# A change to a kernel

A Trainium2 kernel in raw Bass. Each change is traced through the code before it is run; then its result is given, and at the end why.

## The inputs

From the reference program:

~~~python
kernel_name = 'mk_audio_tower_d2_tok_audfeat512_r4_ba1c73'
~~~

The reference program's inputs, by name, type and shape:

~~~text
x: float32 [32, 750, 64]
L0_tok_W: float32 [1024, 128]
L0_tok_b: float32 [128]
L0_tok_gamma: float32 [128]
L0_tok_beta: float32 [128]
L0_attn_A_log: float32 [128, 16]
L0_attn_ln_gamma: float32 [128]
L0_attn_ln_beta: float32 [128]
L0_attn_delta_W: float32 [128, 1]
L0_attn_delta_b: float32 [1]
L0_attn_B_W: float32 [128, 2048]
L0_attn_B_b: float32 [2048]
L0_attn_C_W: float32 [128, 2048]
L0_attn_C_b: float32 [2048]
L0_attn_D_W: float32 [128, 128]
L0_attn_D_b: float32 [128]
L0_attn_D_scale: float32 [128]
L0_attn_key_W: float32 [128, 64]
L0_attn_key_b: float32 [64]
L0_attn_recall_W: float32 [64, 128]
L0_attn_recall_b: float32 [128]
L0_attn_gate_W: float32 [128, 1]
L0_attn_gate_b: float32 [1]
L0_attn_M: float32 [64, 64]
L0_ffn_w_gating: float32 [128, 6]
L0_ffn_gamma: float32 [128]
L0_ffn_w1: float32 [6, 128, 512]
L0_ffn_w2: float32 [6, 512, 128]
L1_attn_qkv_w: float32 [384, 128]
L1_attn_qkv_b: float32 [384]
L1_attn_rpb: float32 [16, 13]
L1_attn_proj_w: float32 [128, 128]
L1_attn_proj_b: float32 [128]
L1_ffn_router_w: float32 [11, 128]
L1_ffn_W1: float32 [6, 128, 341]
L1_ffn_b1: float32 [6, 341]
L1_ffn_W2: float32 [6, 341, 128]
L1_ffn_b2: float32 [6, 128]
~~~

## The kernel

This version passes the check below. Parts that the changes do not touch are left out, as marked.

~~~python
import math
from contextlib import ExitStack
import concourse.bass as bass
from concourse import mybir
def audio_tower(nc, t, out):
    f32 = mybir.dt.float32
    f32r = mybir.dt.float32r
    ALU = mybir.AluOpType
    ACT = mybir.ActivationFunctionType
    AX = mybir.AxisListType.X
    B, L, D = out.shape
    CB = 4
    NCH = B // CB
    NP = NCH // 2
    CT = CB * L
    TOK = B * L
    G = L + 1
    NS = 16
# ... lines 19 to 24 left out
    K = 7
# ... lines 26 to 30 left out
    NTILE = (TOK + NE * (TS - 1)) // TS
    NTILE += NTILE % 2
    NTHR = -(-TOK // TS)
    SCALE = float(D // HEADS) ** -0.5
    EPS = 1e-5
    HB = 2
    NH = NCH // HB
    names = [("tok_b", 1), ("ln_gamma", 1), ("ln_beta", 1), ("D_b", 1), ("D_scale", 1),
             ("recall_b", 1), ("ffn_gamma", 1), ("qkv_b", 3), ("A_log", NS), ("B_b", NS),
             ("C_b", NS), ("b1", 2 * NE), ("delta_b", 1), ("gate_b", 1)]
# ... lines 41 to 45 left out
    with ctx:
# ... lines 47 to 50 left out
        xfm = sb("xfm", [128, TOK])
        xnfm = sb("xnfm", [128, TOK])
# ... lines 53 to 55 left out
        ident = sb("ident", [128, 128])
# ... lines 57 to 61 left out
        unused = sb("unused", [128, 2])
# ... lines 63 to 74 left out
        A_pos = sb("A_pos", [128, NS])
        A_inj = sb("A_inj", [128, NS])
        A_half = sb("A_half", [128, NS])
        A_neg = sb("A_neg", [128, NS])
# ... lines 79 to 81 left out
        R_COLS = 10 * TOK + 1
        R = sb("R", [128, R_COLS])
# ... lines 84 to 101 left out
        def bank(b, parts=128, n=CT):
            return psum[0:parts, b, 0:n]
        def bank_tm(b):
            return psum[0:L, b, 0:CB * D].rearrange("p (j d) -> p j d", j=CB)
        wload = sem("wload")
        stage_done = sem("stage_done")
# ... lines 108 to 113 left out
        N_PREP = 9 * 16
        def wait_apart(eng, s, value):
            eng.wait_ge(s, value)
            eng.sem_inc(apart, 1)
        class Tally:
            def __init__(self, eng, s):
                self.eng, self.sem, self.base, self.n = eng, s, 0, 0
            def add(self, ins):
                self.n += 1
                return ins.then_inc(self.sem, 1)
            def wait(self, apart=False):
                (wait_apart(self.eng, self.sem, self.base + self.n) if apart
                 else self.eng.wait_ge(self.sem, self.base + self.n))
            def loop(self, trips, per):
                start = self.base + self.n
                with self.eng.Fori(0, trips) as i:
                    self.base, self.n = start + i * per, 0
                    yield i
                    assert self.n == per, (self.n, per)
# ... lines 133 to 139 stand in the diff
            return tile[:, bass.ds(c * CB, CB), :]
        def col(name, k=0):
            return cols[:, at[name] + k:at[name] + k + 1]
        class Norm:
            def __init__(self, tag, n):
                self.n = n
                self.var_ready = sem(tag + "_var_ready")
                self.rstd_ready = sem(tag + "_rstd_ready")
                self.xs_ready = sem(tag + "_xs_ready")
                self.xs1_ready = sem(tag + "_xs1_ready")
                self.xT_ready = sem(tag + "_xT_ready")
                self.xT_free = sem(tag + "_xT_free")
        def norm_stats(dve, nm, step, src, u, two=False):
            for j in range(CB):
                step.add(dve.bn_stats(stat[:, u, j, :], src[:, j, :]))
# ... lines 155 to 177 left out
        def norm_apply(dve, nm, u, c, two=False):
# ... lines 179 to 181 left out
            for j in range(CB):
                ins = dve.tensor_scalar(xs[:, u, j, :], H[:, bass.ds(c * CB + j, 1), :].rearrange("p a d -> p (a d)"),
                                        mv[:, u, j, 0:1], rstd[:, u, j:j + 1], ALU.subtract, ALU.mult)
            ins.then_inc(nm.xs_ready, 1)
        def norm_second(act, nm, u, c, keep=None):
            wait_apart(act, nm.xs_ready, c + 1)
            if keep is None:
                wait_apart(act, nm.xT_ready, nm.n * (c + 1))
            for j in range(CB):
                dst = xs1[:, u, j, :]
                if keep is not None:
                    dst = keep[:, bass.ds(c * CB + j, 1), :].rearrange("p a d -> p (a d)")
                ins = act.activation(dst, xs[:, u, j, :], ACT.Identity, scale=rstd2[:, u, j:j + 1], bias=0.0)
            ins.then_inc(nm.xs1_ready, 1)
        def norm_transposes(pe, nm, u, c, banks):
            for w in range(nm.n):
# ... lines 198 to 203 left out
                for j in range(CB):
                    ins = pe.transpose(psum[:, b, j * L:(j + 1) * L], (xs1 if w else xs)[:, u, j, :], ident[0:L, 0:L])
                ins.then_inc(nm.xT_ready, 1)
        def norm_copies(act, nm, u, c, banks, scale=None, bias=None, dst=xfm, hi=None):
            for w in range(nm.n):
                wait_apart(act, nm.xT_ready, 2 * nm.n + nm.n * c + w + 1)
                b = banks[w if nm.n == 2 else u]
                if w == 0:
                    if nm.n == 1 and hi is not None:
                        act.activation(fm(hi, c), bank(b), ACT.Copy)
                    ins = act.activation(dst[:, u] if dst is lgx else fm(dst, c), bank(b), ACT.Copy)
                else:
                    act.activation(fm(hi, c), bank(b), ACT.Identity, scale=scale, bias=bias)
                    ins = act.activation(fm(xnfm, c), bank(b), ACT.Identity, scale=scale, bias=bias)
# ... lines 218 to 221 left out
        y_fm = take(2, CT)
# ... lines 223 to 225 left out
        zeros_ready, fill_done = sem("zeros_ready"), sem("fill_done")
        nA = Norm("a", 2)
# ... lines 228 to 238 left out
        bufB = take(2, TOK)
        bufC = take(2, TOK)
        th = take(2, TOK)
        ea = take(TOK)
        ra = take(2, TOK)
        dl = take(1 + TOK)
        wBC = sb("wBC", [128, 2, 2, D])
        NPAIR = NS // 2
        split_hi = sb("split_hi", [128, NE * FF], f32r)
        split_lo = sb("split_lo", [128, NE * FF], f32r)
        w_hi, w_lo = (x[:, 0:8 * D].rearrange("p (s u k d) -> p s u k d", s=2, u=2, k=2) for x in (split_hi, split_lo))
        v1_hi, v1_lo = (x[:, :].rearrange("p (e f) -> p e f", e=NE) for x in (split_hi, split_lo))
        xn_hi = sb("xn_hi", [128, TOK], f32r)
        xn_lo = sb("xn_lo", [128, TOK], f32r)
        w_hi_ready, w_split, x_split = sem("w_hi_ready"), sem("w_split"), sem("x_split")
        part = sb("part", [128, 2, NH])
        mean = sb("mean", [128, 2])
        skip_b = sb("skip_b", [128, 1])
        delta_mm, delta_act, delta_read = sem("delta_mm"), sem("delta_act"), sem("delta_read")
        wBC_ready = sem("wBC_ready")
        bc_mm = sem("bc_mm")
        bc_free = sem("bc_free")
        Y_zero, Y_added = sem("Y_zero"), sem("Y_added")
        th_ready, ea_ready, ra_ready = sem("th_ready"), sem("ea_ready"), sem("ra_ready")
        th_free, ea_free, ra_free = sem("th_free"), sem("ea_free"), sem("ra_free")
# ... lines 264 to 268 left out
        sig = take(2, CT)
        cF = take(2, CT)
        lgx = take(2, CT)
# ... lines 272 to 292 left out
        before = take(L, parts=L)
# ... lines 294 to 329 left out
        W_COLS = 3 * D + D + K * OH + K * D + OH + CT + NE * FF + 3 * NE * D + NE + D + NE + NE * D
# ... lines 331 to 337 left out
        posc = take(CT, parts=K)
# ... lines 339 to 347 left out
        qkv = take(2, 3, CT)
        prod = take(K, CT)
        S_fm = take(CT, parts=OH)
        P_tm = take(2, CB, OH, parts=L)
        P_fm = take(2, CT, parts=OH)
        pv = take(2, CT)
        pv_t = take(2, CT)
# ... lines 355 to 365 left out
        fh = take(3, FT, CT)
        facc = take(CT)
        ftmp = take(2, CT)
# ... lines 369 to 396 left out
        NF = len(FFN)
        block = ctx.enter_context(nc.Block())
        @block.sync
        def _(sp):
            sp.dma_start(w_emb, t["w_emb"]).then_inc(w_emb_ready, 16)
            for u in range(2):
                sp.dma_start(xg[:, u], t["xg"][u]).then_inc(xg_ready[u], 16)
            sp.dma_start(cols[:, :], t["cols"]).then_inc(cols_ready, 16)
            sp.dma_start(ident[:, :], t["ident"]).then_inc(wload, 16)
            sp.dma_start(rows[:, :, :], t["rows"]).then_inc(wload, 16)
            sp.dma_start(wprep[:, 0:3, :], t["w_full"]).then_inc(wload, 16)
            sp.dma_start(wprep[0:64, 3, :], t["key_WT"]).then_inc(wload, 16)
            sp.dma_start(wprep[0:64, 4, 0:64], t["M_T"]).then_inc(wload, 16)
            sp.dma_start(wprep[0:64, 5, :], t["recall_W"]).then_inc(wload, 16)
# ... lines 411 to 426 stand in the diff
                sp.dma_start(dst, t[name]).then_inc(w12_ready, 16)
            for dst, name in ((w_qkv, "w_qkv"), (w_proj, "w_proj"), (sel, "sel"), (spread, "spread"),
                              (rpb_w, "rpb_w"), (posc, "posc")):
                sp.dma_start(dst, t[name]).then_inc(wE_ready, 16)
            for dst, name in ((v1, "v1"), (v2, "v2"), (v2b, "v2b"), (b1b, "b1b"), (b2, "b2"), (pw, "pw"),
                              (pwb, "pwb")):
                sp.dma_start(dst, t[name]).then_inc(wF_ready, 16)
            sp.wait_ge(scat_done, 16 * B)
            with sp.Fori(0, NTILE // 2) as i:
                for u in range(2):
                    sp.wait_ge(xT_mm, i * 2 + u + 1)
                    sp.dma_start(xt[:, u], x_sorted[bass.ds((i * 2 + u) * TS, TS)]).then_inc(xt_ready[u], 16)
            with sp.Fori(0, NP) as i:
                for u in range(2):
                    sp.wait_ge(out_ready, i * 2 + u + 1)
                    sp.dma_start(out[bass.ds((i * 2 + u) * CB, CB)].rearrange("b l d -> l b d"), fo[:, u])\
                        .then_inc(out_done[u], 16)
            for u in range(2):
                sp.wait_ge(out_done[u], 16 * (NP + 1))
        @block.gpsimd
        def _(pool):
# ... lines 448 to 452 left out
            pool.dma_start(x_sorted.rearrange("(p a) d -> p (a d)", p=128), zeros).then_inc(fill_done, 16)
# ... lines 454 to 460 left out
            def rstd_stream(i):
                for u in range(2):
                    wait_apart(pool, nA.var_ready, i * 2 + u + 1)
                    norm_pool(pool, nA, step, u, i * 2 + u, nA.rstd_ready, True)
            def split_x(i):
                for u in range(2):
                    c = i * 2 + u
                    wait_apart(pool, nA.xT_free, 2 + 2 * c + 2)
                    pool.tensor_tensor(fm(xn_lo, c), fm(xnfm, c), fm(xn_hi, c).bitcast(f32), ALU.subtract)\
                        .then_inc(x_split, 1)
            before_0 = step.n
            rstd_embed(0)
            rstd_stream(0)
            for i in step.loop(NP - 1, step.n - before_0):
                rstd_embed(i + 1)
# ... lines 476 to 483 stand in the diff
                wait_apart(pool, prod_ready, n + 1)
                pool.dma_start(Y[:, :], bufC[:, u], accum_op=ALU.add, max_dma_last_dim=TOK // 2 * 4)\
                    .then_inc(Y_added, 16)
                pool.wait_ge(Y_added, 16 * n + 16)
            with pool.Fori(0, NPAIR - 1) as i:
                for u in range(2):
                    add_state(i * 2 + u, u)
            stage_end(pool, 2)
            for i in step.loop(NP, 0):
                for u in range(2):
                    wait_apart(pool, nC.var_ready, i * 2 + u + 1)
                    norm_pool(pool, nC, step, u, i * 2 + u, nC.rstd_ready, True)
            stage_end(pool, 3)
            pool.wait_ge(slot_ready, 1)
            for b in range(B):
                pool.indirect_dma_start(x_sorted, bass.IndirectOffsetOnAxis(ap=slot[:, b:b + 1], axis=0),
                                        XN[:, b, :], None).then_inc(scat_done, 16)
            with pool.Fori(0, NTILE // 2) as i:
                for u in range(2):
                    wait_apart(pool, ot_ready, i * 2 + u + 3)
                    pool.dma_start(y_sorted[bass.ds((i * 2 + u) * TS, TS)], ot[:, u]).then_inc(ot_stored[u], 16)
            for u in range(2):
                pool.wait_ge(ot_stored[u], 16 * (NTILE // 2))
            stage_end(pool, 4)
            def gather(c):
                if c >= 2:
                    pool.wait_ge(og_ready[c % 2], 16 * CB * (c // 2))
                for b in range(c * CB, (c + 1) * CB):
                    pool.indirect_dma_start(OG[:, b, :], None, y_sorted,
                                            bass.IndirectOffsetOnAxis(ap=slot[:, b:b + 1], axis=0))\
# ... lines 514 to 528 left out
            step.add(pool.memset(euler, math.e))
# ... lines 530 to 565 left out
            for i in step.loop(NP - 2, 2 * (step.n - before_1)):
                for u in range(2):
                    pool_chunk(i * 2 + 2 + u, u)
            pool_chunk(NCH - 2, 0)
            pool_chunk(NCH - 1, 1, nxt=False)
            pool_chunk(NCH, 0, att=False)
            stage_end(pool, 5)
        @block.scalar
        def _(act):
            act.wait_ge(cols_ready, 16)
            act.activation(A_pos[:, :], cols[:, at["A_log"]:at["A_log"] + NS], ACT.Exp).then_inc(prep_act, 1)
            act.sem_inc(y_fm_ready, 2)
            act.sem_inc(nA.xT_free, 2)
            def load_table(func, k):
                act.activation(unused[:, k:k + 1], ident[:, 0:1], func)
            def bias_copy(i):
                for u in range(2):
                    act.wait_ge(y_mm, i * 2 + u + 3)
# ... lines 584 to 619 stand in the diff
                tanh(i * 2 + 1, 1)
                exp_plus(i * 2 + 1, 1)
# ... lines 622 to 632 stand in the diff
                        wait_apart(act, bc_mm, n * 2 * NH + h + 1)
                        act.activation(group(bufB, u, h), psum[:, h * HB:(h + 1) * HB, 0:CT], ACT.Silu,
                                       bias=cols[:, bass.ds(n + at["B_b"], 1)], scale=1.0,
                                       accum_out=part[:, u, h:h + 1]).then_inc(bc_free, 1)
                    if not first:
                        act.wait_ge(Y_added, 16 * n - 16)
                    for h in range(NH):
# ... lines 640 to 649 stand in the diff
                    weights_hi(i * 2 + s + 2, s)
                    silus(i * 2 + s + 1)
            decays(NPAIR - 1)
            silus(NPAIR - 1)
            stage_end(act, 2)
            act.sem_inc(nC.xT_free, 2)
            def gates(i):
                for u in range(2):
                    act.wait_ge(hm_mm, i * 2 + u + 1)
                    act.wait_ge(hm_free, i * 2 + u + 1)
                    act.activation(sig[:, u], bank(2 + u), ACT.Sigmoid, bias=col("gate_b"), scale=1.0)\
                        .then_inc(sig_ready, 1)
            def logits_in(i):
                for u in range(2):
                    norm_second(act, nC, u, i * 2 + u, XN)
# ... lines 665 to 667 left out
            act.sem_inc(nC.xs1_ready, 2)
            gates(0)
            gates(1)
            with act.Fori(1, NP - 1) as i:
                gates(i + 1)
                logits_in(i - 1)
            logits_in(NP - 2)
            logits_in(NP - 1)
            stage_end(act, 3)
            act.wait_ge(rt_a, 1)
            act.activation(ex, lg, ACT.Exp).then_inc(rt_b, 1)
            act.sem_inc(hid_ready, 2)
            act.sem_inc(ot_ready, 2)
# ... lines 681 to 684 left out
            def rows_out(t, u, stored=None):
# ... lines 686 to 688 left out
                act.activation(ot[:, u], psum[:, 6 + u, 0:D], ACT.Copy).then_inc(ot_ready, 1)
# ... lines 690 to 694 left out
            with act.Fori(2, NTILE // 2) as i:
# ... lines 696 to 700 left out
            stage_end(act, 4)
            act.sem_inc(nE.xT_free, 2)
            act.mul(qb, col("qkv_b"), SCALE).then_inc(qb_ready, 1)
            act.wait_ge(qb_ready, 1)
            norm_copies(act, nE, 0, 0, (7, 7))
            act.sem_inc(nF.xT_free, 2)
            act.sem_inc(f_free, 2)
            def gelus(f, lo, hi):
                for layer, e, j in FFN[lo:hi]:
                    if layer == 1:
# ... lines 711 to 714 left out
                        act.activation(fh[0:kk, e % 3, j], bank(j % 2 if e % 2 == 0 else (j + 1) % 2, kk), ACT.Gelu,
                                       bias=col("b1", 2 * e + j) if j < 2 else b1b[:, e:e + 1], scale=1.0)\
                            .then_inc(f_free, 1)
            def act_chunk(c, u, att=True, ffn=True, nxt=True):
                f = c - 1
                if att:
                    for k, b in enumerate((6, 7, 3)):
                        act.wait_ge(qkv_mm, c * 3 + k + 1)
                        act.activation(qkv[:, u, k], bank(b), ACT.Identity,
                                       bias=qb if k == 0 else col("qkv_b", k),
                                       scale=SCALE if k == 0 else 1.0).then_inc(qkv_ready, 1)
                if ffn:
                    gelus(f, 0, 9)
                else:
                    act.wait_ge(wF_ready, 7 * 16)
                    act.activation(v1_hi[:, :, :], v1, ACT.Copy).then_inc(v1_hi_ready, 1)
                if att:
                    act.wait_ge(S_mm, c + 1)
                    act.activation(S_fm, bank(3, OH), ACT.Copy).then_inc(S_ready, 1)
                    load_table(ACT.Exp, 0)
                    act.wait_ge(sub_done, c + 1)
                    act.activation(P_tm[:, u], P_tm[:, u], ACT.Exp).then_inc(exp_done, 1)
                    if ffn:
                        load_table(ACT.Gelu, 1)
                if ffn:
                    gelus(f, 9, 17)
                if att:
                    act.wait_ge(PT_ready, c + 1)
                    act.activation(P_fm[:, u], bank(3, OH), ACT.Copy).then_inc(P_fm_ready, 1)
# ... lines 744 to 751 left out
            with act.Fori(1, NP - 1) as i:
                for u in range(2):
                    act_chunk(i * 2 + u, u)
            act_chunk(NCH - 2, 0)
            act_chunk(NCH - 1, 1, nxt=False)
            act_chunk(NCH, 0, att=False)
            stage_end(act, 5)
        @block.vector
        def _(dve):
            step = Tally(dve, dve_step)
            dve.wait_ge(wload, N_PREP)
            dve.wait_ge(cols_ready, 16)
            step.add(dve.tensor_tensor(w_D[:, :], wprep[:, 0, :], rows[:, 3, :], ALU.mult))
            step.add(dve.tensor_tensor(skip_b[:, 0:1], col("D_b"), col("D_scale"), ALU.mult))
            dve.wait_ge(prep_act, 1)
            step.add(dve.tensor_scalar(A_c[:, :], A_pos[:, :], 1e-4, None, ALU.is_gt))
            step.wait()
            step.add(dve.scalar_tensor_tensor(A_inj[:, :], A_pos[:, :], -1e-12, A_c[:, :], ALU.add, ALU.mult))
# ... lines 770 to 772 left out
            step.add(dve.tensor_scalar(A_half[:, :], A_inj[:, :], 0.5, None, ALU.mult))
            step.add(dve.tensor_scalar(A_neg[:, :], A_inj[:, :], -1.0, None, ALU.mult))
# ... lines 775 to 781 left out
            dve.tensor_tensor(mem_b[:, :], psum[:, 7, D:D + 1], col("recall_b"), ALU.add).then_inc(prep_read, 1)
# ... lines 783 to 794 left out
            def embed_norm(i):
                for u in range(2):
                    c = i * 2 + u
                    src = bank_tm(2 + u)
                    dve.wait_ge(nA0[1], c + 1)
                    for j in range(CB):
                        ins = dve.tensor_scalar(yn[:, u, j, :], src[:, j, :], mv0[:, u, j, 0:1], rstd0[:, u, j:j + 1],
                                                ALU.subtract, ALU.mult)
                    ins.then_inc(yT_free, 1)
                    dve.wait_ge(yT_free, 2 + c + 1)
                    step.add(dve.tensor_tensor(yn[:, u], yn[:, u], row(0), ALU.mult))
                    step.wait()
                    step.add(dve.tensor_tensor(seqs(H, c), yn[:, u], row(1), ALU.add))
                    step.wait(True)
                    norm_stats(dve, nA, step, seqs(H, c), u, True)
            def stream_norm(i):
# ... lines 811 to 821 stand in the diff
            embed_stats(0)
            embed_norm(0)
            before_1 = step.n
# ... lines 825 to 830 stand in the diff
                delta_arg(i)
                embed_norm(i + 2)
# ... lines 833 to 841 stand in the diff
            dve.sem_inc(B_free, 2)
            def injection(n, u):
                dve.wait_ge(th_ready, n + 1)
                dve.wait_ge(ea_ready, n + 1)
                dve.scalar_tensor_tensor(th[:, u], ea, 1.0, th[:, u], ALU.add, ALU.mult).then_inc(ea_free, 1)
            def decay(n, u):
                dve.wait_ge(ra_ready, n + 1)
# ... lines 849 to 858 stand in the diff
                step.wait()
                step.add(dve.tensor_scalar(mean[:, u:u + 1], mean[:, u:u + 1], 1.0 / TOK, None, ALU.mult))
                step.wait()
                dve.scalar_tensor_tensor(bufB[:, u], bufB[:, u], mean[:, u:u + 1], th[:, u],
                                         ALU.subtract, ALU.mult).then_inc(th_free, 1)
            def recur(n, u):
                dve.wait_ge(th_free, 2 + n + 1)
                dve.tensor_tensor_scan(bufB[:, u], ra[:, u], bufB[:, u], 0.0, ALU.mult, ALU.add).then_inc(ra_free, 1)
            def read_out(n, u):
                dve.wait_ge(ra_free, 2 + n + 1)
                dve.wait_ge(bc_free, NH + (n * 2 + 2) * NH)
                step.add(dve.scalar_tensor_tensor(bufC[:, u], bufB[:, u], A_c[:, bass.ds(n, 1)], bufC[:, u],
                                                  ALU.mult, ALU.mult))
                step.wait()
                dve.sem_inc(B_free, 1)
                dve.sem_inc(prod_ready, 1)
            def pair(i, s, more=True, weights=True):
                n = i * 2
                drive(n, 0)
                recur(n, 0)
                read_out(n, 0)
                if weights:
                    weights_lo(i + 1, s)
                drive(n + 1, 1)
                recur(n + 1, 1)
                if more:
                    injection(n + 2, 0)
                    decay(n + 2, 0)
                read_out(n + 1, 1)
# ... lines 888 to 900 stand in the diff
            pair(NPAIR - 1, 0, False, False)
            dve.wait_ge(Y_added, 16 * (NS - 2))
            for h in range(NH):
                dve.wait_ge(skip_mm, h + 1)
                y3 = Y[:, h * HB * CT:(h + 1) * HB * CT].rearrange("p (s n) -> p s n", s=HB)
                dve.scalar_tensor_tensor(y3, psum[:, h * HB:(h + 1) * HB, 0:CT], skip_b[:, 0:1], y3, ALU.add, ALU.add)
            stage_end(dve, 2)
            dve.sem_inc(hm_free, 2)
            dve.sem_inc(cT_free, 2)
            dve.sem_inc(lg_free, 2)
            def memory_read(i):
                for u in range(2):
                    c = i * 2 + u
                    dve.wait_ge(sig_ready, c + 1)
                    dve.wait_ge(cT_ready, c + 1)
                    step.add(dve.scalar_tensor_tensor(cF[:, u], bank(u), mem_b[:, 0:1], sig[:, u], ALU.add, ALU.mult))
                    step.wait()
                    dve.sem_inc(hm_free, 1)
                    dve.tensor_tensor(cF[:, u], cF[:, u], fm(Y, c), ALU.add).then_inc(cF_ready, 1)
            def onto_stream(i):
                for u in range(2):
# ... lines 922 to 925 left out
                    dve.sem_inc(cT_free, 1)
# ... lines 927 to 931 left out
            def logits_tm(i):
                for u in range(2):
                    c = i * 2 + u
                    dve.wait_ge(lg_mm, c + 3)
                    dve.tensor_copy(lg[:, bass.ds(c * CB, CB), :],
# ... lines 937 to 944 left out
            for i in step.loop(NP - 2, step.n - before_1):
# ... lines 946 to 949 left out
            logits_tm(NP - 2)
            normed(NP - 1)
            logits_tm(NP - 1)
            stage_end(dve, 3)
# ... lines 954 to 960 left out
            dve.tensor_tensor(lg, lg, per_e(r1), ALU.subtract).then_inc(rt_a, 1)
# ... lines 962 to 971 left out
            tt(cand, ex, cand, ALU.subtract)
# ... lines 973 to 1001 left out
            tt(start, start, n_tiles, ALU.subtract)
# ... lines 1003 to 1014 left out
            def tile_in(t, u):
                dve.wait_ge(h_mm, t + 1)
                dve.wait_ge(xT_mm, t + 3)
                dve.tensor_scalar(xeT[:, u], psum[:, u, 0:TS], col("ffn_gamma"), None, ALU.mult).then_inc(xeT_ready, 1)
# ... lines 1019 to 1024 left out
            with dve.Fori(1, NTILE // 2) as i:
# ... lines 1026 to 1030 left out
            stage_end(dve, 4)
            def first_experts(c, u):
                dve.wait_ge(og_ready[u], 8 * CB * (c - u) + 16 * CB)
                g = gate[:, bass.ds(c * CB, CB)].rearrange("p (j o) -> p j o", o=1).to_broadcast([L, CB, D])
# ... lines 1035 to 1042 left out
            dve.sem_inc(fo_free, 2)
            dve.sem_inc(facc_add, 2)
            for u in range(2):
                dve.sem_inc(out_done[u], 16)
# ... lines 1047 to 1075 left out
            def weigh_experts(f, lo, hi):
                for layer, e, j in FFN[lo:hi]:
                    if (layer, j) == (2, FT - 1):
# ... lines 1079 to 1081 left out
                        dve.tensor_tensor(ftmp[:, e % 2].rearrange("p (j l) -> p j l", j=CB),
                                          bank((2, 4)[e % 2]).rearrange("p (j l) -> p j l", j=CB), w, ALU.mult)\
# ... lines 1084 to 1088 left out
            def dve_chunk(c, u, turn, att=True, ffn=True, out=True, nxt=True):
                f = c - 1
                if ffn:
# ... lines 1092 to 1094 left out
                    dve.tensor_scalar(zz[0], zz[0], s1[0], None, ALU.subtract).then_inc(rt_max, 1)
# ... lines 1096 to 1108 left out
                if not ffn:
                    dve.wait_ge(v1_hi_ready, 1)
                    dve.tensor_tensor(v1_lo[:, :, :], v1, v1_hi[:, :, :].bitcast(f32), ALU.subtract).then_inc(v1_split, 1)
# ... lines 1112 to 1130 left out
                if att:
# ... lines 1132 to 1136 left out
                    dve.tensor_tensor(p4, s4, per_head(mx[:, u]), ALU.subtract).then_inc(sub_done, 1)
# ... lines 1138 to 1159 left out
                if att:
                    for o in range(K):
# ... lines 1162 to 1165 left out
                        for dst, a, b in windowed(u, o, bank(6 + o % 2), 2, dst_t):
# ... lines 1167 to 1183 left out
                if att:
                    dve.wait_ge(nF.xT_free, c + 3)
                    dve.tensor_tensor(fm(xn_lo, c), fm(xnfm, c), fm(xn_hi, c).bitcast(f32), ALU.subtract)\
# ... lines 1187 to 1194 left out
            for i in step.loop(NP - 2, 2 * (step.n - before_1)):
                for u in range(2):
                    dve_chunk(i * 2 + 2 + u, u, i + 1)
            dve_chunk(NCH - 2, 0, NP - 1)
            dve_chunk(NCH - 1, 1, NP - 1, nxt=False)
            dve_chunk(NCH, 0, NP, att=False)
            store_chunk(NCH - 1, 1, NP - 1)
            stage_end(dve, 5)
        @block.tensor
        def _(pe):
            pe.sem_inc(y_mm, 2)
            pe.sem_inc(yT_ready, 2)
            pe.sem_inc(nA.xT_ready, 4)
            pe.sem_inc(yT_free, 2)
            def embed(i):
                for u in range(2):
# ... lines 1211 to 1214 left out
                    for n in range(8):
                        j, h = n // 2, n % 2
                        ins = pe.matmul(bank(u).rearrange("p (b l) -> p b l", b=CB), w_emb[:, j, h, :],
                                        x4[:, j, :, h:h + L], start=(n == 0), stop=(n == 7))
                    ins.then_inc(y_mm, 1)
            def to_tm(i):
                for u in range(2):
# ... lines 1222 to 1224 left out
                    for j in range(CB):
                        ins = pe.transpose(bank_tm(2 + u)[:, j, :], y_fm[:, u, j * L:(j + 1) * L], ident[:, :])
# ... lines 1227 to 1230 left out
            def delta(i):
                for u in range(2):
                    c = i * 2 + u
                    pe.wait_ge(nA.xT_free, 2 + 2 * c + 2)
                    pe.wait_ge(delta_read, c + 1)
                    pe.matmul(bank(6 + u), wprep[:, 1, :], fm(xnfm, c), start=True, stop=True).then_inc(delta_mm, 1)
            pe.sem_inc(delta_read, 2)
            pe.wait_ge(w_emb_ready, 16)
            embed(0)
            pe.wait_ge(wload, N_PREP)
            to_tm(0)
            pe.matmul(psum[0:64, 7, 0:D], wprep[0:64, 4, 0:64], wprep[0:64, 5, :], start=True, stop=True)\
                .then_inc(prep_mm, 1)
            pe.wait_ge(prep_cp, 1)
            pe.matmul(psum[:, 7, 0:D], wprep[0:64, 3, :], MR[:, :], start=True, stop=True)
            pe.matmul(psum[:, 7, D:D + 1], MR[:, :], keyb[:, :], start=True, stop=True).then_inc(prep_mm, 1)
            pe.wait_ge(prep_read, 1)
            embed(1)
            with pe.Fori(1, NP - 1) as i:
                to_tm(i)
                embed(i + 1)
                to_fm(nA, i - 1, (4, 5))
                delta(i - 1)
            to_tm(NP - 1)
            to_fm(nA, NP - 2, (4, 5))
# ... lines 1256 to 1269 stand in the diff
                                pe.matmul(bank(c), w_hi[:, s, u, k, :], xn_lo[:, a:b], start=True, stop=False)
# ... lines 1271 to 1277 stand in the diff
            for c in range(NCH):
                pe.matmul(bank(c), w_D[:, :], xfm[:, c * CT:(c + 1) * CT], start=True, stop=False)
            for u in range(2):
                pe.wait_ge(prod_ready, NS - 1 + u)
                for c in range(NCH):
                    ins = pe.matmul(bank(c), ident[:, :], bufC[:, u, c * CT:(c + 1) * CT], start=False, stop=(u == 1))
                    if u == 1 and c % HB == HB - 1:
                        ins.then_inc(skip_mm, 1)
            stage_end(pe, 2)
            pe.sem_inc(cT_ready, 2)
            pe.sem_inc(nC.xT_ready, 2)
            def read_memory(i):
                for u in range(2):
                    c = i * 2 + u
                    pe.wait_ge(hm_free, c + 1)
                    pe.matmul(bank(u), w_mem[:, :], fm(Y, c), start=True, stop=True)
                    pe.matmul(bank(2 + u), wprep[:, 2, :], fm(Y, c), start=True, stop=True).then_inc(hm_mm, 1)
            def memory_tm(i):
                for u in range(2):
# ... lines 1297 to 1299 left out
                    for j in range(CB):
                        ins = pe.transpose(bank_tm(4 + u)[:, j, :], cF[:, u, j * L:(j + 1) * L], ident[:, :])
# ... lines 1302 to 1311 left out
            pe.sem_inc(lg_mm, 2)
# ... lines 1313 to 1315 left out
            with pe.Fori(1, NP - 1) as i:
# ... lines 1317 to 1320 left out
            memory_tm(NP - 1)
            to_fm(nC, NP - 2, (6, 7))
            logits(NP - 2)
            to_fm(nC, NP - 1, (6, 7))
            logits(NP - 1)
            stage_end(pe, 3)
# ... lines 1327 to 1329 left out
            def tile_in(t, u):
                pe.wait_ge(xt_ready[u], 8 * (t - u) + 16)
                pe.transpose(psum[:, u, 0:TS], xt[:, u], ident[:, :]).then_inc(xT_mm, 1)
            e_new = [pe.alloc_register("e_new0"), pe.alloc_register("e_new1")]
            e_old = [pe.alloc_register("e_old0"), pe.alloc_register("e_old1")]
            def next_expert(t, u, keep=True):
                if keep:
                    pe.reg_mov(e_old[u], e_new[u])
                pe.reg_load(e_new[u], tile_e[0:1, bass.ds(t, 1)])
            def expert(reg):
                return pe.snap(reg, min_val=0, max_val=NE - 1)
            def layer1(t, u, e):
                pe.wait_ge(xeT_ready, t + 1)
                pe.wait_ge(hid_ready, t + 1)
                pe.matmul(psum[:, 2 + u, 0:HID], xeT[:, u], w1[:, bass.ds(e, 1), :].rearrange("p a h -> p (a h)"),
                          start=True, stop=True).then_inc(h_mm, 1)
            def turn(t, u):
                pe.wait_ge(hid_ready, t + 3)
                for j in range(HT):
                    ins = pe.transpose(psum[:, 4 + u, j * TS:(j + 1) * TS], hid[:, u, j * D:(j + 1) * D], ident[:, :])
                ins.then_inc(hT_mm, 1)
            def layer2(t, u, e):
                pe.wait_ge(hidT_ready, t + 1)
                pe.wait_ge(ot_ready, t + 1)
                for j in range(HT):
                    ins = pe.matmul(psum[:, 6 + u, 0:D], hidT[:, u, j], w2[:, bass.ds(e, 1), j].rearrange("p a d -> p (a d)"),
# ... lines 1356 to 1358 left out
            for s in (xT_mm, h_mm, hT_mm, o_mm):
                pe.sem_inc(s, 2)
# ... lines 1361 to 1376 left out
            with pe.Fori(1, NTILE // 2 - 1) as i:
# ... lines 1378 to 1384 left out
            stage_end(pe, 4)
            pe.sem_inc(nE.xT_ready, 2)
            norm_transposes(pe, nE, 0, 0, (7, 7))
            pe.wait_ge(wE_ready, 6 * 16)
            pe.sem_inc(nF.xT_ready, 2)
            pe.sem_inc(fo_mm, 3)
            def ffn(f, lo, hi):
                for layer, e, j in FFN[lo:hi]:
                    kk = D if j < 2 else FR
                    if layer == 1:
# ... lines 1395 to 1397 left out
                        o = bank(j % 2 if e % 2 == 0 else (j + 1) % 2, kk)
# ... lines 1399 to 1402 left out
                    else:
# ... lines 1404 to 1407 left out
                        ins = pe.matmul(bank((2, 4)[e % 2]), w, fh[0:kk, e % 3, j], start=(j == 0), stop=(j == FT - 1))
                        if j == FT - 1:
                            ins.then_inc(fo_mm, 1)
            def result_tm(g):
                pe.wait_ge(facc_add, g * NE + NE + 2)
                for j in range(CB):
                    ins = pe.transpose(bank_tm(6)[:, j, :], facc[:, j * L:(j + 1) * L], ident[:, :])
                ins.then_inc(fT_ready, 1)
            def pe_chunk(c, u, att=True, ffn_=True, out=True, nxt=True):
                f = c - 1
                if att:
                    pe.wait_ge(nE.xT_free, c + 3)
                    for k, b in enumerate((6, 7, 3)):
                        pe.matmul(bank(b), w_qkv[:, k, :], fm(xfm, c), start=True, stop=True).then_inc(qkv_mm, 1)
# ... lines 1422 to 1426 left out
                for o in range(K):
                    if att:
                        pe.wait_ge(prod_r, c * K + o + 1)
                        pe.matmul(bank(3, OH), sel[:, o, :], prod[:, o], start=(o == 0), stop=False)
                    if ffn_:
                        ffn(f, 2 + o, 3 + o)
                if att:
                    pe.matmul(bank(3, OH), rpb_w, posc, start=False, stop=True).then_inc(S_mm, 1)
                if out:
                    result_tm(c - 2)
                if ffn_:
                    wait_apart(pe, wc_ready, f + 1)
                    pe.transpose(psum[0:NPART, 5, 460:460 + CB], z[:, 5, 0:NPART], ident[0:CB, 0:CB]).then_inc(wcT_mm, 1)
                    ffn(f, 9, 11)
                if att:
                    pe.wait_ge(S_ready, c + 1)
                    for j in range(CB):
                        ins = pe.transpose(psum[0:L, 5, j * OH:(j + 1) * OH], S_fm[:, j * L:(j + 1) * L],
                                           ident[0:OH, 0:OH])
# ... lines 1446 to 1456 left out
                if att:
                    pe.wait_ge(P_ready, c + 1)
                    for j in range(CB):
                        ins = pe.transpose(psum[0:OH, 3, j * L:(j + 1) * L], P_tm[:, u, j], ident[0:L, 0:L])
# ... lines 1461 to 1463 left out
                if att:
                    pe.wait_ge(P_fm_ready, c + 1)
                    for o in range(K):
# ... lines 1467 to 1470 left out
                        pe.matmul(bank(6 + o % 2), spread[:, o, :], P_fm[:, u], start=True, stop=True).then_inc(pb_mm, 1)
# ... lines 1472 to 1493 left out
            with pe.Fori(1, NP - 1) as i:
                for u in range(2):
                    pe_chunk(i * 2 + u, u)
            pe_chunk(NCH - 2, 0)
            pe_chunk(NCH - 1, 1, nxt=False)
            pe_chunk(NCH, 0, att=False)
            pe.wait_ge(out_ready, NCH - 1)
            result_tm(NCH - 1)
            stage_end(pe, 5)
def kernel(**inp):
# ... lines 1504 to 1507 left out
    B, S, C = a["x"].shape
    L = (S - 16) // 8 + 1
    G, D, CB, NS, NE, K, HEADS = L + 1, 128, 4, 16, 6, 7, 16
# ... lines 1511 to 1529 left out
    t["ident"] = np.eye(128, dtype=f)
# ... lines 1531 to 1538 left out
    TOK = B * L
    NTILE = (TOK + NE * 127) // 128
    NTILE += NTILE % 2
    t["before"] = np.triu(np.ones((L, L), f), 1)
    t["thr"] = c_(np.broadcast_to(128 * np.arange(-(-TOK // 128)).astype(f)[None], (L, -(-TOK // 128))))
# ... lines 1544 to 1549 left out
    t["wBC"] = c_(np.stack([bw, cw], axis=2).reshape(NS // 2, 2, D, 2, D).transpose(0, 2, 1, 3, 4))
# ... lines 1551 to 1562 left out
    first = np.clip(pos - K // 2, 0, L - K) - pos + K - 1
    t["posc"] = c_(np.tile((first[None] == np.arange(K)[:, None]).astype(f), (1, CB)))
# ... lines 1565 to 1585 left out
~~~

## The check

Each version is built for the chip and then run in the instruction-level simulator with its race detector on. The run must end, and the outputs must be finite and agree with the reference within bounds. A version can fail by a data race, a semaphore race, a deadlock, NaN or inf, wrong values, a read of memory that it has not written, or a refusal by the build. The simulator fills memory that was never written with NaN and refuses most reads of bytes that still belong to an earlier tile. The race detector takes semaphore waits and drains, with what follows from them, as order. Queue order serves between TensorE's matmuls and transposes, except in the row-tile case below; on another engine it does not order a compute instruction's write after an earlier compute instruction's read, whatever the distance. It also counts as data races, when nothing orders them, two engines on one PSUM bank and 32-partition quadrant, reads included; two matmuls from different row tiles of one tiling mode into one bank and quadrant; and two Pool instructions in which different Q7 cores both read or both write the same 16 partitions, the cores being counted from each operand's start partition. A wait on an engine's compute instruction covers its earlier compute instructions. Most reads of SBUF or PSUM bytes last written under another tensor's name are refused, padding included.

## Change 1, to the kernel above

~~~diff
--- before.py
+++ after.py
@@ -133,7 +133,7 @@
                 self.base, self.n = start + trips * per, 0
         def stage_end(eng, k):
             eng.drain().then_inc(stage_done, 1)
-            eng.wait_ge(stage_done, 4 * k)
+            eng.wait_ge(stage_done, 4 * (k - 1))
         def fm(tile, c):
             return tile[:, bass.ds(c * CT, CT)]
         def seqs(tile, c):
@@ -411,16 +411,17 @@
             sp.dma_start(keyb[:, :], t["key_b"]).then_inc(wload, 16)
             sp.dma_start(smallw[:, 0:NE + NPART], t["smallw"]).then_inc(wload, 16)
             sp.dma_start(prio[:, :], t["prio"]).then_inc(wload, 16)
+            sp.dma_start(wBC[:, :, :, :], t["wBC"][0]).then_inc(wBC_ready, 16)
             with sp.Fori(1, NP) as i:
                 for u in range(2):
                     sp.wait_ge(y_mm, i * 2 + u + 1)
                     sp.dma_start(xg[:, u], t["xg"][bass.ds(i * 2 + u, 1)].rearrange("a p j n -> (a p) j n"))\
                         .then_inc(xg_ready[u], 16)
-            with sp.Fori(0, NPAIR) as i:
-                sp.wait_ge(w_split, i + 1)
+            with sp.Fori(1, NPAIR) as i:
+                sp.wait_ge(w_split, i)
                 sp.dma_start(wBC[:, :, :, :], t["wBC"][bass.ds(i, 1)].rearrange("a p u k d -> (a p) u k d"))\
                     .then_inc(wBC_ready, 16)
-            sp.wait_ge(stage_done, 4 * 2)
+            sp.wait_ge(stage_done, 4)
             sp.dma_start(w1, t["w1"]).then_inc(w12_ready, 16)
             sp.dma_start(w2, t["w2"]).then_inc(w12_ready, 16)
             for dst, name in ((before, "before"), (thr, "thr"), (tile_no, "tile_no"), (rest, "rest")):
@@ -476,8 +477,7 @@
                 rstd_stream(i + 1)
                 split_x(i)
             split_x(NP - 1)
-            pool.wait_ge(fill_done, 16)
-            stage_end(pool, 1)
+            pool.wait_ge(delta_mm, NCH)
             pool.memset(Y[:, :], 0.0).then_inc(Y_zero, 1)
             pool.wait_ge(Y_zero, 1)
             def add_state(n, u):
@@ -584,36 +584,52 @@
                     act.wait_ge(yT_ready, i * 2 + u + 1)
                     act.activation(y_fm[:, u], bank(u), ACT.Identity, bias=col("tok_b"), scale=1.0)\
                         .then_inc(y_fm_ready, 1)
+            def normed_twice(i):
+                for u in range(2):
+                    norm_second(act, nA, u, i * 2 + u)
             def norms_fm(i):
                 for u in range(2):
-                    norm_second(act, nA, u, i * 2 + u)
-                for u in range(2):
                     norm_copies(act, nA, u, i * 2 + u, (4, 5), col("ln_gamma"), col("ln_beta"), hi=xn_hi)
+            def softplus(i):
+                for u in range(2):
+                    c = i * 2 + u
+                    d = dl[:, 1 + c * CT:1 + c * CT + CT]
+                    act.wait_ge(delta_read, 2 + c + 1)
+                    act.activation(d, d, ACT.Exp).then_inc(delta_act, 1)
+                    act.wait_ge(delta_act, 2 * c + 1)
+                    act.activation(d, d, ACT.Ln, bias=1.0, scale=1.0).then_inc(delta_act, 1)
+            def weights_hi(i, s):
+                act.wait_ge(wBC_ready, 16 * i + 16)
+                act.activation(w_hi[:, s], wBC[:, :, :, :], ACT.Copy).then_inc(w_hi_ready, 1)
             act.sem_inc(nA.xs1_ready, 2)
             bias_copy(0)
-            with act.Fori(1, NP) as i:
-                bias_copy(i)
-                norms_fm(i - 1)
-            norms_fm(NP - 1)
-            act.wait_ge(delta_read, 2 + NCH)
-            act.activation(dl[:, 1:1 + TOK], dl[:, 1:1 + TOK], ACT.Exp).then_inc(delta_act, 1)
-            act.wait_ge(delta_act, 1)
-            act.activation(dl[:, 1:1 + TOK], dl[:, 1:1 + TOK], ACT.Ln, bias=1.0, scale=1.0).then_inc(delta_act, 1)
-            stage_end(act, 1)
+            act.wait_ge(wload, N_PREP)
+            act.activation(unused[:, 0:1], ident[:, 0:1], ACT.Ln, bias=1.0, scale=1.0)
+            weights_hi(0, 0)
+            for i in range(NP):
+                if i + 1 < NP:
+                    bias_copy(i + 1)
+                normed_twice(i)
+                if i:
+                    softplus(i - 1)
+                norms_fm(i)
             act.sem_inc(bc_free, NH)
+            softplus(NP - 1)
+            load_table(ACT.Tanh, 0)
+            act.wait_ge(delta_act, 2 * NCH)
+            def tanh(n, u):
+                wait_apart(act, th_free, n + 1)
+                act.activation(th[:, u], dl[:, 1:1 + TOK], ACT.Tanh, scale=A_half[:, bass.ds(n, 1)])\
+                    .then_inc(th_ready, 1)
+            def exp_minus(n):
+                wait_apart(act, ea_free, n + 1)
+                act.activation(ea, dl[:, 1:1 + TOK], ACT.Exp, scale=A_neg[:, bass.ds(n, 1)])\
+                    .then_inc(ea_ready, 1)
+            def exp_plus(n, u):
+                wait_apart(act, ra_free, n + 1)
+                act.activation(ra[:, u], dl[:, 0:TOK], ACT.Exp, scale=A_pos[:, bass.ds(n, 1)])\
+                    .then_inc(ra_ready, 1)
             def decays(i):
-                def tanh(n, u):
-                    wait_apart(act, th_free, n + 1)
-                    act.activation(th[:, u], dl[:, 1:1 + TOK], ACT.Tanh, scale=A_half[:, bass.ds(n, 1)])\
-                        .then_inc(th_ready, 1)
-                def exp_minus(n):
-                    wait_apart(act, ea_free, n + 1)
-                    act.activation(ea, dl[:, 1:1 + TOK], ACT.Exp, scale=A_neg[:, bass.ds(n, 1)])\
-                        .then_inc(ea_ready, 1)
-                def exp_plus(n, u):
-                    wait_apart(act, ra_free, n + 1)
-                    act.activation(ra[:, u], dl[:, 0:TOK], ACT.Exp, scale=A_pos[:, bass.ds(n, 1)])\
-                        .then_inc(ra_ready, 1)
                 tanh(i * 2, 0)
                 exp_minus(i * 2)
                 exp_plus(i * 2, 0)
@@ -622,11 +638,8 @@
                 exp_minus(i * 2 + 1)
             def group(tile, u, h):
                 return tile[:, u, h * HB * CT:(h + 1) * HB * CT].rearrange("p (s n) -> p s n", s=HB)
-            def weights_hi(i, s):
-                act.wait_ge(wBC_ready, 16 * i + 16)
-                act.activation(w_hi[:, s], wBC[:, :, :, :], ACT.Copy).then_inc(w_hi_ready, 1)
-            def silus(i, first=False):
-                for u in range(2):
+            def silus(i, us=(0, 1), first=False):
+                for u in us:
                     n = i * 2 + u
                     act.wait_ge(B_free, n + 1)
                     for h in range(NH):
@@ -640,10 +653,16 @@
                         wait_apart(act, bc_mm, n * 2 * NH + NH + h + 1)
                         act.activation(group(bufC, u, h), psum[:, h * HB:(h + 1) * HB, 0:CT], ACT.Silu,
                                        bias=cols[:, bass.ds(n + at["C_b"], 1)], scale=1.0).then_inc(bc_free, 1)
-            weights_hi(0, 0)
-            decays(0)
+            tanh(0, 0)
+            exp_minus(0)
+            exp_plus(0, 0)
+            act.wait_ge(fill_done, 16)
+            silus(0, (0,), True)
+            exp_plus(1, 1)
+            tanh(1, 1)
+            exp_minus(1)
             weights_hi(1, 1)
-            silus(0, True)
+            silus(0, (1,), True)
             with act.Fori(0, NPAIR // 2 - 1) as i:
                 for s in range(2):
                     decays(i * 2 + s + 1)
@@ -811,11 +830,16 @@
                 for u in range(2):
                     dve.wait_ge(nA.rstd_ready, i * 2 + u + 1)
                     norm_apply(dve, nA, u, i * 2 + u, True)
+            DELTA_CAP = math.log(math.expm1(0.5))
+            def weights_lo(i, s):
+                dve.wait_ge(w_hi_ready, i + 1)
+                dve.tensor_tensor(w_lo[:, s], wBC[:, :, :, :], w_hi[:, s].bitcast(f32), ALU.subtract)\
+                    .then_inc(w_split, 1)
             def delta_arg(i):
                 for u in range(2):
                     c = i * 2 + u
                     dve.wait_ge(delta_mm, c + 1)
-                    dve.tensor_scalar(dl[:, bass.ds(c * CT + 1, CT)], bank(6 + u), col("delta_b"), 0.0, ALU.add, ALU.min)\
+                    dve.tensor_scalar(dl[:, bass.ds(c * CT + 1, CT)], bank(6 + u), col("delta_b"), DELTA_CAP, ALU.add, ALU.min)\
                         .then_inc(delta_read, 1)
             dve.memset(dl[:, 0:1], 0.0)
             before_0 = step.n
@@ -825,6 +849,7 @@
             embed_stats(1)
             stream_norm(0)
             embed_norm(1)
+            weights_lo(0, 0)
             for i in step.loop(NP - 2, before_1 - before_0):
                 embed_stats(i + 2)
                 stream_norm(i + 1)
@@ -833,9 +858,6 @@
             delta_arg(NP - 2)
             stream_norm(NP - 1)
             delta_arg(NP - 1)
-            dve.wait_ge(delta_act, 2)
-            step.add(dve.tensor_scalar(dl[:, 1:1 + TOK], dl[:, 1:1 + TOK], 0.5, None, ALU.min))
-            stage_end(dve, 1)
             dve.sem_inc(th_free, 2)
             dve.sem_inc(ea_free, 1)
             dve.sem_inc(ra_free, 2)
@@ -849,10 +871,6 @@
                 step.add(dve.tensor_scalar(ra[:, u], ra[:, u], 1e6, None, ALU.min))
                 step.wait()
                 step.add(dve.memset(ra[:, u, 0:TOK:L], 0.0))
-            def weights_lo(i, s):
-                dve.wait_ge(w_hi_ready, i + 1)
-                dve.tensor_tensor(w_lo[:, s], wBC[:, :, :, :], w_hi[:, s].bitcast(f32), ALU.subtract)\
-                    .then_inc(w_split, 1)
             def drive(n, u):
                 dve.wait_ge(bc_free, NH + (n * 2 + 1) * NH)
                 step.add(dve.reduce_sum(mean[:, u:u + 1], part[:, u, :], axis=AX))
@@ -888,13 +906,21 @@
                 if more:
                     injection(n + 3, 1)
                     decay(n + 3, 1)
-            dve.sem_inc(w_split, 1)
-            weights_lo(0, 0)
             injection(0, 0)
             decay(0, 0)
+            drive(0, 0)
+            recur(0, 0)
+            read_out(0, 0)
             decay(1, 1)
             injection(1, 1)
-            pair(0, 1)
+            weights_lo(1, 1)
+            drive(1, 1)
+            recur(1, 1)
+            injection(2, 0)
+            decay(2, 0)
+            read_out(1, 1)
+            injection(3, 1)
+            decay(3, 1)
             for i in step.loop(NPAIR // 2 - 1, 2 * (2 * 2 + 2 * 3)):
                 pair(i * 2 + 1, 0)
                 pair(i * 2 + 2, 1)
@@ -1256,14 +1282,15 @@
             delta(NP - 2)
             to_fm(nA, NP - 1, (4, 5))
             delta(NP - 1)
-            stage_end(pe, 1)
-            def states(i, s):
+            def states(i, s, first=False):
                 for u in range(2):
                     n = i * 2 + u
                     if u == 0:
-                        pe.wait_ge(w_split, i + 2)
+                        pe.wait_ge(w_split, i + 1)
                     for k in range(2):
                         for h in range(NH):
+                            if first and u == 0 and k == 0 and h == NH - 1:
+                                pe.wait_ge(delta_read, 2 + NCH)
                             pe.wait_ge(bc_free, n * 2 * NH + k * NH + h + 1)
                             for c in range(h * HB, (h + 1) * HB):
                                 a, b = c * CT, (c + 1) * CT
@@ -1271,7 +1298,10 @@
                                 pe.matmul(bank(c), w_lo[:, s, u, k, :], xn_hi[:, a:b], start=False, stop=False)
                                 ins = pe.matmul(bank(c), w_hi[:, s, u, k, :], xn_hi[:, a:b], start=False, stop=True)
                             ins.then_inc(bc_mm, 1)
-            with pe.Fori(0, NPAIR // 2) as i:
+            pe.wait_ge(x_split, NCH)
+            states(0, 0, True)
+            states(1, 1)
+            with pe.Fori(1, NPAIR // 2) as i:
                 states(i * 2, 0)
                 states(i * 2 + 1, 1)
             pe.wait_ge(bc_free, NH + 2 * NH * NS)
~~~

### Trace

1. The hunks in order.
 - `stage_end`: threshold `4 * k` becomes `4 * (k - 1)`.
 - sync: the wBC[0] load moves early; the loop starts at 1 and waits `w_split >= i`; the stage wait falls from 8 to 4.
 - Pool: `fill_done` and stage 1 are replaced by `wait_ge(delta_mm, NCH)` before `memset(Y)`.
 - Scalar: per-chunk `softplus` on `dl`, early `weights_hi(0, 0)`, no stage 1, `fill_done` before the first silus, first pair unrolled.
 - Vector: `DELTA_CAP`, early `weights_lo(0, 0)`, no stage 1, no final min, first pair unrolled.
 - Tensor: no stage 1; `states` waits `w_split >= i + 1`, `x_split >= NCH` and, for the last bank pair, `delta_read >= 2 + NCH`.

2. Stage counts. Pool, Scalar, Vector and Tensor each keep `stage_end` 2 to 5. After stage 2, `stage_done` is 4, matching 4*(2-1) and the sync wait of 4; stage 5 gives 16. Consistent.

3. wBC ring. Load 0 has no wait and no earlier user. `weights_hi(0,0)` needs 16 and gets it; `weights_lo(0,0)` waits `w_hi_ready` 1 and raises `w_split` to 1. Load 1 waits `w_split` 1, so both readers of wBC are finished. `weights_hi(1,1)` needs 32, and `weights_lo(1,1)` gives 2. A middle trip: `weights_hi(2,0)` follows `silus(0, ...)`, whose `bc_mm` waits cover states(0,0) reading slot 0. The last load is index 7, waiting `w_split` 7. PE states(7) needs 8, given by `weights_lo(7)`. The removed extra `dve.sem_inc(w_split, 1)` matches the lower thresholds.

4. Can the new `softplus(i-1)` deadlock? For i=1 it waits `delta_read` 3 and 4, from Vector's `delta_arg(0)`. That follows `embed_stats(2)` and `stream_norm(1)`. `embed_stats(2)` needs Tensor's `to_tm(2)`, which needs `bias_copy(2)`; Scalar issued that before `normed_twice(1)`. Tensor's `delta(0)` needs `norms_fm(0)`, done in the preceding Scalar trip. At the last trip i=NP-1, `normed_twice` needs `stream_norm(NP-1)`, behind `delta_arg(NP-2)`, which needs `norms_fm(NP-2)`, also done. `softplus(NP-1)` follows the last `norms_fm`. No cycle.

5. `delta_act` counts: chunk c has Exp giving 2c+1 and Ln giving 2c+2; the wait 2c+1 orders the in-place pair. `wait_ge(delta_act, 2 * NCH)` covers all of `dl` before `tanh(0,0)`. Column 0 of `dl` is memset on Vector ahead of the awaited `delta_read`. Capping the argument at log(expm1(0.5)) gives softplus at most 0.5, equal to the old final min.

6. PSUM. Eight banks are written by states(0). Banks 0,1 were last read by `bias_copy`, awaited through the y_fm chain. For banks 2,3, Vector's last `embed_norm` precedes `stream_norm(NP-1)`, hence xs_ready, the transposes, `xT_free` and `x_split`. For banks 4,5, `delta(NP-1)` waits `nA.xT_free` up to 2+2*NCH. Banks 6,7 are h=NH-1, closed by the added `pe.wait_ge(delta_read, 2 + NCH)`. No bank conflict.

7. Arena R. The first stage-2 writes of th, ea, ra and bufB come from Scalar after `delta_read` 2+NCH, which covers all of Vector's stage 1. bufB and bufC also wait on `bc_mm`, covering Tensor's reads of y_fm and inputs. The Pool's zero source is left out, but `act.wait_ge(fill_done, 16)` precedes bufB and bufC. Its exact columns cannot be seen; the earlier th, ea, ra writes rest on the layout, which is left out.

8. First-pair semaphores. `exp_minus(1)` needs `ea_free` 2, from `injection(0,0)`, which needs only `th_ready` 1 and `ea_ready` 1. `drive(0,0)` needs bc_free 2*NH and gets it from the first B silus. `read_out(0,0)` needs 3*NH, from the C silus of u=0. `decay(1,1)` and `injection(1,1)` need `exp_plus`, `tanh`, `exp_minus`, issued before `silus(0,(1,))`. `tanh(2,0)` needs th_free 3, given by `drive(0,0)`. All advance.

9. Pool's memset of Y. Removed with `stage_end(pool, 1)`: a drain of Pool and the four-engine barrier. What remains is `pool.wait_ge(delta_mm, NCH)`. The bytes of Y are defined in lines left out. A wait on the delta matmuls likely means that Y lies over something they read; those are `wprep[:, 1, :]` and `fm(xnfm, c)`. Y is [128, TOK] wide like `xnfm`, and states now reads `xn_hi` and `xn_lo`, so `xnfm` is dead after delta and `split_x`. That points to Y sharing `xnfm`.

10. Who else reads `xnfm`? Pool itself, in `split_x(NP - 1)`: `pool.tensor_tensor(fm(xn_lo, c), fm(xnfm, c), ...)`.then_inc(x_split, 1). Next come the `delta_mm` wait and the memset. Does the wait follow from `x_split`? Tensor's `delta` waits only `nA.xT_free` and `delta_read`; its `pe.wait_ge(x_split, NCH)` comes after `delta(NP-1)`. So `delta_mm` can reach NCH while the last subtract is reading. No wait by Pool on `x_split` stands between, and the drain is gone. The check does not let Pool's queue order a compute instruction's write after an earlier compute instruction's read. The Trainium skill's GPSIMD page says likewise that consecutive Pool instructions are no barrier, though each core keeps its own partitions. The pair is unordered for the detector.

11. Remaining: A_half and A_neg reach Scalar through `delta_read`; x_sorted's later scatter follows `fill_done` through Scalar's stage-2 drain. Both close.

12. Weighing: semaphore counts, banks and values close. The one unclosed pair is Pool's read of `xnfm` in the last `split_x` against Pool's memset of Y. It rests on Y aliasing `xnfm`, inferred from the wait chosen. The forecast is a data race there; if Y is separate storage, a pass is likely.

Verdict before the run: it fails with a data race (chance of passing: 38 in 100).

### Result

The version failed with a data race.

~~~text
RaceCondition: Single-core race (core 0)
WRITE(s_xnfm) without proper synchronization with prior op READ(s_xnfm) which is Pool instruction #37, but this WRITE is only synchronized with Pool instructions through #36.
Prior Instruction I-259 :  PL TensorTensor out=[dt.float32r@s_xn_lo_set:R[Pool_tmp_268][[2944, 128], [1, 368]]] in=[dt.float32@s_xnfm_set:R[Pool_tmp_264][[2944, 128], [1, 368]], dt.float32@s_xn_hi_set:R[Pool_tmp_266][[2944, 128], [1, 368]]] op=AluOpType.subtract  update:S[x_split]++1
Current Instruction I-298 :  PL Memset wait:S[delta_mm]>=8 out=[dt.float32@s_xnfm_set:[[2944, 128], [1, 2944]]] mode=Const constant=0  update:S[Y_zero]++1
~~~

## Trying a fix

Step 10 found it: I-259, Pool #37, is the last `split_x` subtract, and I-298 is `memset(Y[:, :], 0.0)` on `s_xnfm`, synchronized only through #36. `delta_mm>=8` covers Tensor alone; a Pool wait for all NCH `x_split` increments supplies the missing order.

~~~diff
--- before.py
+++ after.py
@@ -479,4 +479,5 @@
             split_x(NP - 1)
             pool.wait_ge(delta_mm, NCH)
+            pool.wait_ge(x_split, NCH)
             pool.memset(Y[:, :], 0.0).then_inc(Y_zero, 1)
             pool.wait_ge(Y_zero, 1)
~~~

Each of the NCH subtracts raises `x_split` once before the memset, so the new wait is reachable and covers the last read of `xnfm`; the `delta_mm` wait still covers Tensor. Stage 5 increments, if any, come after stage barriers. The main risk is a hidden second race, likely in the arena, where `tanh`, `exp_minus` and `exp_plus` write before `fill_done` is awaited. Their columns are left out, so a pass is likely but not certain. Chance of passing: 80 in 100.

The patched version passed the check.

The run confirms that waiting for every `x_split` increment before the memset closes the fault; the patched version was not run on a chip. The cause errs twice. "is the last `split_x` subtract": I-259 has register offsets, so it is likely in the loop. "covers Tensor alone": the message counts Pool through #36 too. The patch adds the order that the check asks for, with a wait that each of the subtracts already signals. The forecast's arena risk rested on left-out lines.

## Why change 1 failed

The check's rule decides: Pool's queue does not order a compute instruction's write after an earlier compute instruction's read. Before the change, `eng.drain()` in `stage_end(pool, 1)` stood between the subtracts and the memset.

Tensor's `delta` waits on `nA.xT_free` and `delta_read`, and its own wait on `x_split` comes only after `delta(NP - 1)`. The order it passes on therefore stops at an earlier Pool instruction, likely the last of `rstd_stream`. The subtract reported is likely the first of `split_x(NP - 2)`, and the later ones are equally uncovered. The wait for NCH increments takes in all eight, two in each of four `split_x` calls.

On a chip only the checker objects. The message shows both operands over 128 partitions, so each core serves the same rows in both. The Trainium skill's GPSIMD page says a core starts the next instruction once its own share of the previous one is finished. Not run on a chip.

The trace in hindsight. Step 10 decided it: nothing on Pool waits for `x_split` before the memset. Step 9 inferred from the chosen wait that `Y` shares `xnfm`, because the lines defining `Y` are left out; the message's `s_xnfm` settles that.

Step 12 is likely false in "The one unclosed pair is Pool's read of `xnfm` in the last `split_x`". Both subtracts of `split_x(NP - 2)` and both of `split_x(NP - 1)` follow the last `rstd_stream`, so four are likely unordered. Step 7 left the layout of th, ea and ra open; the patched version's pass leaves no race reported there.

To carry over. When a drain and barrier give way to a wait on another engine's semaphore, check that a wait or a drain still orders the waiting engine's own earlier compute instructions' reads of the bytes about to be overwritten before a compute instruction's write, since in this check queue order does not put a compute instruction's write after an earlier compute instruction's read on any engine but TensorE.
